# A change to a kernel

A Trainium2 kernel in Tile for eight cores. Each change is traced through the code before it is run; then its result is given, and at the end why.

## The inputs

From the reference program:

~~~python
kernel_name = 'mk_early_fusion_d1_tok_img1024_r4_171921'
~~~

The reference program's inputs, by name, type and shape, before any split over the cores:

~~~text
x: bfloat16 [16, 3, 112, 112]
txt: bfloat16 [16, 77, 256]
L0_tok_W: bfloat16 [256, 768]
L0_tok_b: bfloat16 [256]
L0_attn_W_attn: bfloat16 [3072, 256]
L0_attn_b_attn: bfloat16 [3072]
L0_attn_W_proj: bfloat16 [256, 1024]
L0_attn_b_proj: bfloat16 [256]
L0_ffn_in_proj_w: bfloat16 [4, 768, 256]
L0_ffn_in_proj_b: bfloat16 [4, 768]
L0_ffn_out_proj_w: bfloat16 [4, 256, 256]
L0_ffn_out_proj_b: bfloat16 [4, 256]
L0_ffn_ln1_w: bfloat16 [4, 256]
L0_ffn_ln1_b: bfloat16 [4, 256]
L0_ffn_lin1_w: bfloat16 [4, 1024, 256]
L0_ffn_lin1_b: bfloat16 [4, 1024]
L0_ffn_lin2_w: bfloat16 [4, 256, 1024]
L0_ffn_lin2_b: bfloat16 [4, 256]
L0_ffn_ln2_w: bfloat16 [4, 256]
L0_ffn_ln2_b: bfloat16 [4, 256]
L0_ffn_gate_w: bfloat16 [4, 256]
L0_ffn_gate_b: bfloat16 [4]
~~~

## The kernel

This version passes the check below. Parts that the changes do not touch are left out, as marked.

~~~python
from concourse import mybir
import concourse.bass as bass
BF = mybir.dt.bfloat16
F32 = mybir.dt.float32
U32 = mybir.dt.uint32
ACT = mybir.ActivationFunctionType
OP = mybir.AluOpType
ET = mybir.EngineType
T = 126
EPS = 1e-5
GROUP = [list(range(8))]
PAIRS = ("core_a", "core_b")
ALL8 = PAIRS + ("hbm",)
def input_shard_spec():
    return {
        "x": (ALL8, None, None, None),
        "txt": (ALL8, None, None),
        "L0_attn_W_proj": (None, ALL8),
        "L0_ffn_in_proj_w": (PAIRS, "hbm", None),
        "L0_ffn_out_proj_w": (PAIRS, None, "hbm"),
        "L0_ffn_lin1_w": (PAIRS, "hbm", None),
        "L0_ffn_lin2_w": (PAIRS, None, "hbm"),
    }
class Event:
    def __init__(self, t=None):
        self.t = t
def O(**c):
    return ("op", list(c.items()), False)
def N(**c):
    return ("op", list(c.items()), True)
class Cost(float):
    cols = None
def pe(cols, n=1, dyn=0):
    c = Cost(max(cols / 1950.0, n * 0.03, dyn * 0.107))
    c.cols = cols
    return c
class Proc:
    def __init__(self, gen, prio, t):
        self.gen, self.prio, self.ready, self.pend, self.eng, self.req = gen, prio, t, t, None, None
class Sched:
    def __init__(self, banks, filler):
        self.t = {e: 0.0 for e in "PAVG"}
        self.t["P"] = 0.8
        self.filler = filler
        self.recent = []
        self.free = [0.0] * banks
        self.procs = []
    def add(self, gen, prio=0, t=0.0):
        p = Proc(gen, prio, t)
        self.procs.append(p)
        self.step(p, None)
# ... lines 52 to 71 left out
    def start(self, p):
        r = p.req
        if r[0] == "wait":
            return None if r[1].t is None else (max(p.ready, r[1].t), 0, None)
        if r[0] == "bank":
# ... lines 77 to 83 left out
        return best
    def run(self):
        while self.procs:
            cand = [(self.start(p), p) for p in self.procs]
            cand = [(s, p) for s, p in cand if s is not None]
            assert cand, "nothing can run"
            lo = min(s[0] for s, _ in cand)
            s, p = min((x for x in cand if x[0][0] <= lo + 0.06), key=lambda x: (x[1].prio, x[0][0]))
            r = p.req
            if r[0] == "wait":
                p.ready = s[0]
                self.step(p, None)
            elif r[0] == "bank":
                p.ready = max(p.ready, self.free[r[1] - 1])
                del self.free[:r[1]]
                self.step(p, None)
            else:
                if s[2] == "P":
                    while s[0] - self.t["P"] > 0.3:
                        self.recent = [x for x in self.recent if x[0] > self.t["P"] - 3.4]
                        if sum(x[1] for x in self.recent) < 4400:
                            self.filler()
                            self.recent.append((self.t["P"], 512))
                            self.t["P"] += 0.27
                        else:
                            self.t["P"] += 0.1
                    c = getattr(s[1], "cols", None)
                    self.recent.append((s[0], s[1] * 1200 if c is None else c))
                end = s[0] + s[1]
                self.t[s[2]] = end
                p.eng = s[2]
                if r[2]:
                    p.pend = max(p.pend, end)
                else:
                    p.ready = end
                self.step(p, s[2])
class K:
    def __init__(self, tc, ins, outs):
        self.tc, self.nc, self.ins, self.out = tc, tc.nc, ins, outs[0]
    def loads(self):
        nc, sb, ins = self.nc, self.sb, self.ins
        sp, ac = nc.sync.dma_start, nc.scalar.dma_start
        self.xA = xA = sb.tile([42, 16, 112], BF, name="xA")
        sp(out=xA[:], in_=ins["x"].rearrange("b c (g p) w -> (b c g) p w", p=16))
        self.wtok = wtok = sb.tile([128, 2, 768], BF, name="wtok")
        ac(out=wtok[:], in_=ins["L0_tok_W"].rearrange("(c p) k -> p c k", p=128))
        self.raw = raw = sb.tile([128, 16, 256], BF, name="raw")
        wv = ins["L0_attn_W_attn"].rearrange("(s m p) d -> p s m d", s=3, p=128)
        rv = raw[:].rearrange("p (s m) d -> p s m d", s=2)
        rows = self.rows1
        self.txt = txt = sb.tile([77, 2, 256], BF, name="txt")
        sp(out=txt[:], in_=ins["txt"].rearrange("b t d -> t b d"))
        sp(out=rows[0:1, 0:256], in_=ins["L0_tok_b"].rearrange("(a d) -> a d", a=1))
        sp(out=rv[:, 0, 0:2, :], in_=wv[:, 0, 0:2, :])
        ac(out=rv[:, 1, 0:2, :], in_=wv[:, 1, 0:2, :])
        sp(out=self.bt[0:16], in_=ins["L0_attn_b_attn"].rearrange("(m p) -> m p", p=128)[0:16])
        sp(out=rv[:, 0, 2:8, :], in_=wv[:, 0, 2:8, :])
        ac(out=rv[:, 1, 2:8, :], in_=wv[:, 1, 2:8, :])
        sa = sb.tile([128, 4, 128], BF, name="sh_a")
        sp(out=sa[:, 2:4, :], in_=ins["L0_attn_W_proj"].rearrange("(o p) d -> p o d", p=128))
        pid = nc.sync.partition_id()
        sp(out=sa[:, 0:2, :].rearrange("p k d -> p (k d)"), in_=ins["L0_attn_W_attn"][bass.ds(pid * 128 + 2048, 128), :])
        sp(out=rows[0:1, 512:1536], in_=ins["L0_attn_b_attn"].rearrange("(a d) -> a d", a=1)[:, 2048:3072])
        si = sb.tile([128, 8, 128], BF, name="sh_i")
        sp(out=si[:, 0:6, :].rearrange("p (o k) d -> p o (k d)", k=2),
           in_=ins["L0_ffn_in_proj_w"].rearrange("e (o p) d -> p (e o) d", p=128))
        sp(out=si[:, 6:8, :], in_=ins["L0_ffn_out_proj_w"].rearrange("e (o p) d -> p (e o) d", p=128))
        s1 = sb.tile([128, 8, 128], BF, name="sh_1")
        sp(out=s1[:].rearrange("p (o k) d -> p o (k d)", k=2),
           in_=ins["L0_ffn_lin1_w"].rearrange("e (o p) d -> p (e o) d", p=128))
        s2 = sb.tile([128, 8, 128], BF, name="sh_2")
        sp(out=s2[:].rearrange("p (o k) d -> p o (k d)", k=4),
           in_=ins["L0_ffn_lin2_w"].rearrange("e (o p) d -> p (e o) d", p=128))
        self.sh = [sa, si, s1, s2]
        sp(out=rows[0:1, 256:512], in_=ins["L0_attn_b_proj"].rearrange("(a d) -> a d", a=1))
        self.gw = gw = sb.tile([4, 256], BF, name="gw")
        sp(out=gw[:], in_=ins["L0_ffn_gate_w"][:, :])
        self.gb = gb = sb.tile([1, 4], BF, name="gb")
        sp(out=gb[:], in_=ins["L0_ffn_gate_b"].rearrange("(a e) -> a e", a=1))
        er = self.erows
        for i, n in ((0, "L0_ffn_out_proj_b"), (1, "L0_ffn_lin2_b"), (3, "L0_ffn_ln2_b"), (4, "L0_ffn_ln2_w")):
            sp(out=er[i:i + 1, :], in_=ins[n].rearrange("e (a d) -> a e d", a=1))
        ib = ins["L0_ffn_in_proj_b"]
        sp(out=er[2:3, :].rearrange("a (e d) -> a e d", e=4), in_=ib.rearrange("e (m d) -> m e d", m=3)[2:3])
        tb = self.etab
        sp(out=tb[0:2], in_=ib.rearrange("e (m p) -> m e p", p=128)[0:2])
        sp(out=tb[8:16], in_=ins["L0_ffn_lin1_b"].rearrange("e (m p) -> m e p", p=128))
        sp(out=tb[16:18], in_=ins["L0_ffn_ln1_w"].rearrange("e (m p) -> m e p", p=128))
        sp(out=tb[18:20], in_=ins["L0_ffn_ln1_b"].rearrange("e (m p) -> m e p", p=128))
    def consts(self):
        nc, sb = self.nc, self.sb
        g, v = nc.gpsimd, nc.vector
        def tile(shape, dt, name):
            t = sb.tile(shape, dt, name=name)
            setattr(self, name, t)
            return t
        def sel(t, pattern, op, fill, base, cm):
            g.affine_select(out=t, in_=t, pattern=pattern, compare_op=op, fill=fill, base=base, channel_multiplier=cm)
# ... lines 182 to 204 left out
        colf = tile([128, 1], F32, "colf")
# ... lines 206 to 224 left out
        cz = tile([T, T], F32, "cz")
# ... lines 226 to 232 left out
        tmp = sb.tile([128, 4, 2], F32, name="partmp")
# ... lines 234 to 246 left out
        tile([T, 96], F32, "rz")
        tile([T, 8], F32, "es")
        tile([128, 2, 2, T], BF, "x2T")
        tile([128, 2, 2, T], BF, "hT")
        tile([128, 8, 2, 2, T], BF, "qk_")
        tile([128, 2, 2, 147], BF, "xT")
        tile([128, 6, 256], BF, "wT")
        tile([128, 4, 1024], BF, "wa")
        tile([128, 8, 512], BF, "wa2")
        tile([128, 8], F32, "gT")
        tile([1, 4], F32, "gbf")
    def mm(self, shape=(128, 512), dt=F32):
        return self.ps.tile(list(shape), dt, name="mm", tag="mm")
    def cp(self, e, out, in_):
        if e == "A":
            self.nc.scalar.copy(out=out, in_=in_)
        elif e == "V":
            self.nc.vector.tensor_copy(out=out, in_=in_)
        else:
            self.nc.gpsimd.tensor_copy(out=out, in_=in_)
    def mul(self, *a, **k):
        self.nc.tensor.matmul(*a, **k)
    def tr(self, out, in_):
        n = in_.partition_size()
        self.nc.tensor.transpose(out, in_, self.idb[0:n, 0:n])
    def sel(self, r, n):
        return self.idb[:, r:r + n].unsqueeze(2).to_broadcast([128, n, T])
    def wblock(self, blocks, out, ev):
        n = len(blocks)
        yield ("bank", 1)
        pt = self.mm((128, 1024), BF)
        for i in range(0, n, 4):
            yield O(P=pe(128, 1) * min(4, n - i))
            for j in range(i, min(n, i + 4)):
                self.tr(pt[:, j * 128:j * 128 + 128], blocks[j])
        e = yield O(V=0.6 * n / 8, A=0.9 * n / 8)
        self.cp(e, out, pt[:, 0:n * 128])
        yield ("free", 1)
        yield ("set", ev)
    def share(self, idx, order, name):
# ... lines 287 to 289 left out
        every = self.wa2 if name == "a" else self.sb.tile([128, 8, n], BF, name=f"w_{name}")
        if name != "a":
            setattr(self, "w" + name, every[:].rearrange("p r f -> p (r f)"))
        yield ("wait", self.dma["s" + name])
        mine = sh[:].rearrange("p a b -> p (a b)")
        yield from self.wblock([sh[:, b, :] for b in order], mine, Event())
# ... lines 296 to 299 left out
        if name == "a":
            yield ("wait", self.dma["wa"])
            yield ("set", self.ev["wv"])
    def image(self):
        nc, sb = self.nc, self.sb
        yield ("wait", self.dma["x"])
        xB = sb.tile([42, 2, 7, 128], BF, name="xB")
        for h in range(2):
# ... lines 308 to 321 left out
        for n in ("wtA", "wtB"):
            yield ("wait", self.ev[n])
        yield ("bank", 1)
        ph = self.mm((98, 256))
        yield O(P=pe(7 * 256))
# ... lines 327 to 330 left out
        xn = sb.tile([98, 256], BF, name="xni")
        yield from self.norm(ph[:], xn[:])
        yield N(A=0.28)
        self.hi = sb.tile([98, 256], BF, name="hi")
# ... lines 335 to 337 left out
        pt = self.mm((128, 2, 98), BF)
        yield O(P=0.12)
# ... lines 340 to 345 left out
    def text(self):
        nc, sb, w = self.nc, self.sb, self.work
        yield ("wait", self.dma["txt"])
        mv = w.tile([77, 2, 2], F32, name="mvt", bufs=1)
        for b in range(2):
            st = w.tile([T, 6], F32, name="st")
# ... lines 352 to 355 left out
        rs = w.tile([77, 2], F32, name="rst", bufs=1)
        yield O(A=0.19)
        nc.scalar.activation(out=rs[:], in_=mv[:, :, 1], func=ACT.Ln, bias=self.eps[0:77, :])
        yield O(A=0.1)
        nc.scalar.activation(out=rs[:], in_=rs[:], func=ACT.Exp, scale=-0.5)
        xn = sb.tile([77, 2, 256], BF, name="xnt")
        yield ("bank", 1)
        pt = self.mm((128, 2, 2, 78), BF)
# ... lines 364 to 374 left out
    def stats(self, src, cost=0.34):
        nc, w = self.nc, self.work
        n = src.partition_size()
        st = w.tile([T, 6], F32, name="st")
        yield O(V=cost)
        nc.vector.bn_stats(out=st[0:n], in_=src)
        mv = w.tile([T, 2], F32, name="mv")
        yield O(V=0.08)
        nc.vector.bn_aggr(out=mv[0:n], in_=st[0:n])
        rs = w.tile([T, 1], F32, name="rs")
        yield O(A=0.19)
        nc.scalar.activation(out=rs[0:n], in_=mv[0:n, 1:2], func=ACT.Ln, bias=self.eps[0:n, :])
        yield O(A=0.1)
        nc.scalar.activation(out=rs[0:n], in_=rs[0:n], func=ACT.Exp, scale=-0.5)
        return mv[0:n], rs[0:n]
    def norm(self, src, dst):
        mv, rs = yield from self.stats(src)
        yield O(V=0.45)
        self.nc.vector.tensor_scalar(out=dst, in0=src, scalar1=mv[:, 0:1], scalar2=rs, op0=OP.subtract, op1=OP.mult)
    def tables(self):
        nc = self.nc
        yield ("wait", self.dma["g"])
        yield ("bank", 1)
        pg = self.mm((128, 8), BF)
        yield O(P=0.1)
        for k in range(2):
            self.tr(pg[:, k * 4:k * 4 + 4], self.gw[:, k * 128:k * 128 + 128])
        yield O(V=0.08)
        nc.vector.tensor_copy(out=self.gT[:], in_=pg[:])
        yield ("free", 1)
        yield O(V=0.08)
        nc.vector.tensor_copy(out=self.gbf[:], in_=self.gb[:])
    def qk(self, c):
        nc = self.nc
        for n in ("hT", "tT", f"wa{c // 2}"):
            yield ("wait", self.ev[n])
        yield ("bank", 1)
        pq = self.mm((128, 2, 2 * T))
        for i in range(2):
            biased = i == 0 or c == 0
            yield O(P=pe(252 * (2 + biased)))
            if biased:
                self.mul(pq[:, i, :], lhsT=self.bt[:], rhs=self.idb[:, i * 8 + c:i * 8 + c + 1].to_broadcast([128, 2 * T]),
                         start=True, stop=False)
            for k in range(2):
                o = ((c % 2 * 2 + i) * 2 + k) * 128
                self.mul(pq[:, i, :], lhsT=self.wa[:, c // 2, o:o + 128], rhs=self.hT[:, k].rearrange("p b t -> p (b t)"),
                         start=(k == 0 and not biased), stop=(k == 1))
        e = yield O(A=0.48, V=0.6)
        self.cp(e, self.qk_[:, c].rearrange("p i b t -> p i (b t)"), pq[:])
        yield ("free", 1)
        yield ("set", self.ev[f"qk{c}"])
    def values(self, b):
        for n in ("hT", "tT", "wv"):
            yield ("wait", self.ev[n])
        for half in range(2):
            yield ("bank", 1)
            pv = self.mm((T, 512))
            yield O(P=pe(1536))
            o = half * 512
            self.mul(pv[:], lhsT=self.esel[:, 0, :], rhs=self.rows1[:, 512 + o:1024 + o], start=True, stop=False)
            for k in range(2):
                self.mul(pv[:], lhsT=self.hT[:, k, b, :], rhs=self.wa2[:, half * 4:half * 4 + 4, k * 128:k * 128 + 128],
                         start=False, stop=(k == 1))
            e = yield O(V=0.6, A=0.48)
            self.cp(e, self.vA[:, b, half * 8:half * 8 + 8, 0:64], pv[:].rearrange("p (h d) -> p h d", d=64))
            yield ("free", 1)
        yield ("set", self.ev[f"v{b}"])
    def mask(self, b):
        nc, sb, w = self.nc, self.sb, self.work
        yield ("wait", self.ev["qk0"])
        yield ("bank", 1)
        pb = self.mm((T, 2, T))
        yield O(P=0.2)
        self.mul(pb[:, 0, :], lhsT=self.qk_[0:64, 0, 0, b, :], rhs=self.qk_[0:64, 0, 1, b, :], start=True, stop=True)
        s0 = w.tile([T, T], F32, name="s0", bufs=2)
        yield O(V=0.2)
        nc.vector.scalar_tensor_tensor(out=s0[:], in0=pb[:, 0, :], scalar=0.0, in1=self.sl[:], op0=OP.max, op1=OP.mult)
        yield O(P=0.28)
        self.mul(pb[:, 1, :], lhsT=self.tri[:], rhs=s0[:], start=True, stop=True)
        ff = pb[:, 1, :]
        wk = w.tile([T, T], F32, name="wk", bufs=2)
        yield O(V=0.2)
        nc.vector.scalar_tensor_tensor(out=wk[:], in0=ff, scalar=-1.0, in1=self.neg[:], op0=OP.mult, op1=OP.add)
        ec = w.tile([T, T], F32, name="ec", bufs=2)
        yield N(A=0.16)
        nc.scalar.activation(out=ec[:], in_=ff, func=ACT.Exp, scale=-1.0)
        nff = sb.tile([T, T], F32, name=f"nff{b}")
        yield N(A=0.16)
        nc.scalar.activation(out=nff[:], in_=ff, func=ACT.Copy, scale=-1.0)
        nc.gpsimd.tensor_tensor(out=ec[:], in0=ec[:], in1=self.cz[:], op=OP.mult)
        yield ("free", 1)
        m8 = w.tile([T, 8], F32, name="m8", bufs=2)
# ... lines 468 to 472 left out
        keep = sb.tile([T, T], F32, name=f"keep{b}")
        yield O(V=0.2)
        nc.vector.scalar_tensor_tensor(out=keep[:], in0=wk[:], scalar=-2e38, in1=self.dg[:], op0=OP.is_lt, op1=OP.max)
        m = w.tile([T, T], BF, name="m", bufs=2)
        yield O(V=0.2)
        nc.vector.tensor_tensor(out=m[:], in0=keep[:], in1=ec[:], op=OP.mult)
        self.nff[b] = (nff, keep)
        yield ("bank", 1)
        pt = self.mm((T, T), BF)
        yield O(P=0.08)
        self.tr(pt[:], m[:])
        mT = self.mT[b] = sb.tile([T, T], BF, name=f"mT{b}")
        e = yield O(V=0.13, A=0.16)
        self.cp(e, mT[:], pt[:])
        yield ("free", 1)
        yield ("set", self.ev[f"m{b}"])
    def scores(self, b, g):
        nc = self.nc
        for c in range(4):
            yield ("wait", self.ev[f"qk{g * 4 + c}"])
        pT = self.pT[b][:, g]
        yield ("bank", 2)
        s = [self.mm((T, 4, T)) for _ in range(2)]
        yield O(P=0.6)
        for c in range(4):
            for r in range(2):
                rr = slice(r * 64, r * 64 + 64)
                self.mul(s[r][:, c, :], lhsT=self.qk_[rr, g * 4 + c, 1, b, :], rhs=self.qk_[rr, g * 4 + c, 0, b, :],
                         start=True, stop=True)
        for r in range(2):
            yield N(A=0.57)
            i = b * 4 + g * 2 + r
            nc.scalar.activation(out=pT[:, r], in_=s[r][:], func=ACT.Exp, scale=0.125, accum_out=self.es[:, i:i + 1])
        yield ("join",)
        yield ("free", 2)
        yield ("wait", self.ev[f"m{b}"])
        yield O(V=0.6)
        v = pT.rearrange("k r c q -> k (r c) q")
        nc.vector.tensor_tensor(out=v, in0=v, in1=self.mT[b][:].unsqueeze(1).to_broadcast([T, 8, T]), op=OP.mult)
        yield ("set", self.ev[f"p{b}{g}"])
    def attn(self, b):
        nc, w = self.nc, self.work
        pT = self.pT[b]
        yn = w.tile([T, 16, 64], BF, name="yn", bufs=2)
        yield ("wait", self.ev[f"v{b}"])
        for h0, n in ((0, 4), (4, 4), (8, 4), (12, 4)):
            yield ("wait", self.ev[f"p{b}{h0 // 8}"])
            yield ("bank", 1)
            py = self.mm((T, n, 65))
            yield O(P=pe(65 * n, 2 * n))
            for i in range(n):
                h = h0 + i
                self.mul(py[:, i, :], lhsT=pT[:, h // 8, h % 2, h % 8 // 2, :], rhs=self.vA[:, b, h, :], start=True, stop=True)
            rz = self.rz[:, b * 16 + h0:b * 16 + h0 + n]
            yield O(V=0.09)
            nc.vector.reciprocal(out=rz, in_=py[:, :, 64])
            yield O(V=0.34)
            nc.vector.tensor_tensor(out=yn[:, h0:h0 + n, :], in0=py[:, :, 0:64],
                                    in1=rz.unsqueeze(2).to_broadcast([T, n, 64]), op=OP.mult)
            yield ("free", 1)
        ynf = yn[:].rearrange("q h d -> q (h d)")
        yT = w.tile([128, 8, T], BF, name="yT", bufs=2)
        yield ("bank", 2)
        pt = self.mm((128, 8, T), BF)
        po = self.mm((T, 256))
        yield N(P=pe(768))
        self.mul(po[:], lhsT=self.esel[:, 0, :], rhs=self.rows1[:, 256:512], start=True, stop=False)
        self.mul(po[:], lhsT=self.shift[:], rhs=self.txt[:, b, :], start=False, stop=False)
        self.mul(po[:], lhsT=self.shI[:, b, :], rhs=self.hi[:], start=False, stop=False)
        for c0 in (0, 4):
            yield O(P=pe(512))
            for c in range(c0, c0 + 4):
                self.tr(pt[:, c, :], ynf[:, c * 128:c * 128 + 128])
            e = yield N(A=0.48, V=0.33)
            self.cp(e, yT[:, c0:c0 + 4], pt[:, c0:c0 + 4])
        yield ("join",)
        yield ("free", 1)
        yield O(P=pe(8 * 256))
        for c in range(8):
            self.mul(po[:], lhsT=yT[:, c, :], rhs=self.wa2[:, c, 256:512], start=False, stop=(c == 7))
        yield ("set", self.ev[f"po{b}"])
        h2 = self.h2[:, b, :]
        yield N(A=0.28)
        nc.scalar.copy(out=h2, in_=po[:])
        yield from self.norm(po[:], self.x[:, b, :])
        yield ("free", 1)
        yield ("add", self.gate(b))
        xb = w.tile([T, 256], BF, name="xb", bufs=2)
        e = yield O(A=0.27, V=0.2)
        self.cp(e, xb[:], self.x[:, b, :])
        yield ("bank", 1)
        pt = self.mm((128, 2, T), BF)
        yield O(P=0.15)
        for k in range(2):
            self.tr(pt[:, k, :], xb[:, k * 128:k * 128 + 128])
        e = yield O(A=0.27, V=0.2)
        self.cp(e, self.x2T[:, b], pt[:])
        yield ("free", 1)
        yield ("set", self.ev[f"x2T{b}"])
    def gate(self, b):
        nc, sb, w = self.nc, self.sb, self.work
        yield ("bank", 1)
        ps = self.mm((128, 16))
        yield O(P=0.5)
        for k in range(2):
            self.mul(ps[:, k:k + 1], lhsT=self.x[:, b, k * 128:k * 128 + 128], rhs=self.colf[0:T, :], start=True, stop=True)
        xm = w.tile([128, 2], F32, name="xm", bufs=2)
        yield O(V=0.08)
        nc.vector.tensor_scalar(out=xm[:], in0=ps[:, 0:2], scalar1=1.0 / T, scalar2=None, op0=OP.mult)
        yield O(P=0.4)
        for k in range(2):
            self.mul(ps[0:1, 4:8], lhsT=xm[:, k:k + 1], rhs=self.gT[:, k * 4:k * 4 + 4], start=(k == 0), stop=(k == 1))
        lg = w.tile([1, 8], F32, name="lg", bufs=2)
        nc.gpsimd.memset(lg[:, 4:8], -1e30)
        yield O(V=0.08)
        nc.vector.tensor_tensor(out=lg[:, 0:4], in0=ps[0:1, 4:8], in1=self.gbf[:], op=OP.add)
        mx = w.tile([1, 8], F32, name="mx", bufs=2)
        ix = sb.tile([1, 8], U32, name=f"ix{b}")
        yield O(V=0.16)
        nc.vector.max_with_indices(out_max=mx[:], out_indices=ix[:], in_=lg[:])
        yield ("add", self.gatew(b, mx, ps))
        if b == 0:
            yield ("wait", self.ev["po1"])
        yield O(P=1.9)
        self.exp_of[b] = [nc.values_load(ix[0:1, s:s + 1], engines=[ET.PE], min_val=0, max_val=3,
                                         skip_runtime_bounds_check_because="index of the largest of four") for s in range(2)]
        yield ("set", self.ev[f"e{b}"])
        offs = [nc.values_load(ix[0:1, s:s + 1], engines=[ET.SP], min_val=0, max_val=3,
                               skip_runtime_bounds_check_because="index of the largest of four") * 2048 for s in range(2)]
        for s in range(2):
            for i, src in enumerate((self.wl1, self.wl2)):
                nc.sync.dma_start(out=self.own[b * 2 + s][:, i * 2048:i * 2048 + 2048], in_=src[:, bass.ds(offs[s], 2048)])
            yield ("set", self.ev[f"w{b * 2 + s}"])
    def gatew(self, b, mx, ps):
        nc, sb, w = self.nc, self.sb, self.work
        ng = w.tile([1, 1], F32, name="ng", bufs=2)
        yield O(V=0.08)
        nc.vector.tensor_scalar(out=ng[:], in0=mx[:, 0:1], scalar1=-1.0, scalar2=None, op0=OP.mult)
        ge = w.tile([1, 4], F32, name="ge", bufs=2)
        gs = w.tile([1, 1], F32, name="gs", bufs=2)
        yield O(A=0.3)
        nc.scalar.activation(out=ge[:], in_=mx[:, 0:4], func=ACT.Exp, bias=ng[:], accum_out=gs[:])
        yield O(V=0.08)
        nc.vector.reciprocal(out=gs[:], in_=gs[:])
        yield O(V=0.14)
        nc.vector.tensor_scalar(out=ge[:, 0:2], in0=ge[:, 0:2], scalar1=gs[:], scalar2=None, op0=OP.mult)
        yield O(P=0.45)
        self.mul(ps[:, 8:10], lhsT=self.onesf[:], rhs=ge[:, 0:2], start=True, stop=True)
        gv = self.gv[b] = sb.tile([128, 2], F32, name=f"gv{b}")
        yield O(V=0.08)
        nc.vector.tensor_copy(out=gv[:], in_=ps[:, 8:10])
        yield ("free", 1)
        gl = w.tile([128, 2, T], BF, name="gl", bufs=2)
        for s in range(2):
            yield O(V=0.2)
            nc.vector.tensor_scalar(out=gl[:, s, :], in0=self.esel[:, 3, :], scalar1=gv[:, s:s + 1], scalar2=None, op0=OP.mult)
        yield ("wait", self.ev[f"e{b}"])
        yield ("bank", 1)
        pa = self.mm((T, 256))
        yield O(P=0.45)
        for s in range(2):
            self.mul(pa[:], lhsT=gl[:, s, :], rhs=self.erows[:, bass.ds(self.exp_of[b][s] * 256, 256)], start=(s == 0), stop=(s == 1))
        yield O(V=0.38)
        nc.vector.tensor_tensor(out=self.acc[:, b, :], in0=pa[:], in1=self.h2[:, b, :], op=OP.add)
        yield ("free", 1)
        yield ("set", self.ev[f"acc{b}"])
    def expert(self, b, slot):
        nc, sb, w = self.nc, self.sb, self.work
        yield ("wait", self.ev[f"x2T{b}"])
        yield ("wait", self.ev[f"e{b}"])
        e = self.exp_of[b][slot]
        base = e * 2048
        xT = self.x2T[:, b]
        tab = self.etab[:].rearrange("p e f -> p (e f)")[:, bass.ds(e * 128, 128)]
        row = self.erows[:, bass.ds(e * 256, 256)]
        yield ("bank", 1)
        pq = self.mm((128, 4, T))
        yield O(P=pe(1260, 9, 9))
        self.mul(pq[:, 0:2, :], lhsT=tab, rhs=self.sel(0, 2), start=True, stop=True)
        for m in range(4):
            for k in range(2):
                o = m // 3 * 1024 + k * 384 + m % 3 * 128
                self.mul(pq[:, m, :], lhsT=self.wi[:, bass.ds(base + o, 128)], rhs=xT[:, k, :],
                         start=(m >= 2 and k == 0), stop=(k == 1), skip_group_check=True)
        qm = w.tile([128, 2, 2, T], BF, name="qm")
        kT = w.tile([128, 2, T], BF, name="kf")
        for p in range(2):
            eng = yield N(A=0.36, V=0.4)
            if eng == "A":
                nc.scalar.activation(out=qm[:, p], in_=pq[:, 0:2, :], func=ACT.Identity, scale=self.par[:, p:p + 1])
            else:
                nc.vector.tensor_scalar(out=qm[:, p], in0=pq[:, 0:2, :], scalar1=self.par[:, p:p + 1], scalar2=None, op0=OP.mult)
        eng = yield N(A=0.27, V=0.33)
        self.cp(eng, kT[:], pq[:, 2:4, :])
        yield ("join",)
        yield ("free", 1)
        yield ("add", self.fvalues(b, slot, e, row), 10 + b * 2 + slot)
        pT = w.tile([T, 4, 4, T], BF, name="pT")
        for half in range(2):
            yield ("bank", 2)
            s = [self.mm((T, 4, T)) for _ in range(2)]
            yield O(P=0.5)
            for i in range(4):
                for r in range(2):
                    rr = slice((half * 2 + r) * 32, (half * 2 + r) * 32 + 32)
                    self.mul(s[r][:, i, :], lhsT=kT[rr, i // 2, :], rhs=qm[rr, i % 2, i // 2, :], start=True, stop=True)
            yield ("add", self.exps(pT, half, s, b * 2 + slot))
        for half in range(2):
            yield ("wait", self.ev[f"f{b * 2 + slot}{half}"])
        yield ("wait", self.ev[f"fv{b * 2 + slot}"])
        v = self.vF[:, b * 2 + slot]
        yield ("bank", 1)
        po = self.mm((T, 16, 17))
        yield O(P=0.9)
        for r in range(4):
            for c in range(2):
                for p in range(2):
                    h = c * 8 + r * 2 + p
                    self.mul(po[:, h, :], lhsT=pT[:, r, c * 2 + p, :], rhs=v[:, h, :], start=True, stop=True)
        i0 = 32 + (b * 2 + slot) * 16
        rz = self.rz[:, i0:i0 + 16]
        yield O(V=0.1)
        nc.vector.reciprocal(out=rz, in_=po[:, :, 16])
        on = w.tile([T, 16, 16], BF, name="on")
        yield O(V=0.36)
        nc.vector.tensor_tensor(out=on[:], in0=po[:, :, 0:16], in1=rz.unsqueeze(2).to_broadcast([T, 16, 16]), op=OP.mult)
        yield ("free", 1)
        yield ("bank", 1)
        pt = self.mm((128, 2, T), BF)
        onf = on[:].rearrange("q h d -> q (h d)")
        yield O(P=0.25)
        for k in range(2):
            self.tr(pt[:, k, :], onf[:, k * 128:k * 128 + 128])
        oT = w.tile([128, 2, T], BF, name="oT")
        eng = yield O(A=0.27, V=0.25)
        self.cp(eng, oT[:], pt[:])
        yield ("free", 1)
        yield ("bank", 1)
        pr = self.mm((T, 256))
        yield O(P=pe(1024, 5, 3))
        self.mul(pr[:], lhsT=self.esel[:, 0, :], rhs=row, start=True, stop=False)
        for k in range(2):
            self.mul(pr[:, k * 128:k * 128 + 128], lhsT=xT[:, k, :], rhs=self.idb[:], start=False, stop=False)
        for k in range(2):
            self.mul(pr[:], lhsT=oT[:, k, :], rhs=self.wi[:, bass.ds(base + k * 1024 + 768, 256)], start=False, stop=(k == 1))
        n1 = w.tile([T, 256], BF, name="n1")
        yield from self.norm(pr[:], n1[:])
        yield ("free", 1)
        yield ("bank", 1)
        pt = self.mm((128, 512), BF)
        p1 = pt[:, 0:2 * T].rearrange("p (k t) -> p k t", k=2)
        yield O(P=0.25)
        for k in range(2):
            self.tr(p1[:, k, :], n1[:, k * 128:k * 128 + 128])
        x1 = w.tile([128, 2, T], BF, name="x1")
        nw = self.nw[b * 2 + slot]
        for k in range(2):
            eng = yield N(V=0.3, A=0.3)
            if eng == "A":
                nc.scalar.activation(out=x1[:, k, :], in_=p1[:, k, :], func=ACT.Identity, scale=nw[:, 8 + k:9 + k],
                                     bias=nw[:, 10 + k:11 + k])
            else:
                nc.vector.tensor_scalar(out=x1[:, k, :], in0=p1[:, k, :], scalar1=nw[:, 8 + k:9 + k], scalar2=nw[:, 10 + k:11 + k],
                                        op0=OP.mult, op1=OP.add)
        yield ("join",)
        yield ("free", 1)
        f = w.tile([128, 8, T], BF, name="f")
        own = self.own[b * 2 + slot]
        yield ("wait", self.ev[f"w{b * 2 + slot}"])
        for half in range(2):
            yield ("bank", 1)
            pf = self.mm((128, 4, T))
            for j in range(4):
                yield O(P=pe(2 * T, 2))
                for k in range(2):
                    o = half * 1024 + k * 512 + j * 128
                    self.mul(pf[:, j, :], lhsT=own[:, o:o + 128], rhs=x1[:, k, :], start=(k == 0), stop=(k == 1))
            yield ("add", self.relu(f, half, pf, b * 2 + slot))
        yield ("bank", 1)
        p2 = self.mm((T, 2, 256))
        yield O(P=pe(768, 4, 2))
        self.mul(p2[:, 1, :], lhsT=self.esel[:, 4, :], rhs=row, start=True, stop=True)
        self.mul(p2[:, 0, :], lhsT=self.esel[:, 1, :], rhs=row, start=True, stop=False)
        for k in range(2):
            self.mul(p2[:, 0, k * 128:k * 128 + 128], lhsT=x1[:, k, :], rhs=self.idb[:], start=False, stop=False)
        for half in range(2):
            yield ("wait", self.ev[f"r{b * 2 + slot}{half}"])
            yield O(P=pe(1024, 4))
            for c in range(half * 4, half * 4 + 4):
                self.mul(p2[:, 0, :], lhsT=f[:, c, :], rhs=own[:, 2048 + c * 256:2304 + c * 256], start=False, stop=(c == 7))
        mv, rs = yield from self.stats(p2[:, 0, :])
        rg = w.tile([T, 1], F32, name="rg")
        yield ("wait", self.ev[f"acc{b}"])
        yield O(V=0.08)
        nc.vector.tensor_tensor(out=rg[:], in0=rs[:], in1=self.gv[b][0:T, slot:slot + 1], op=OP.mult)
        t = w.tile([T, 256], F32, name="t")
        yield O(V=0.4)
        nc.vector.tensor_scalar(out=t[:], in0=p2[:, 0, :], scalar1=mv[:, 0:1], scalar2=rg[:], op0=OP.subtract, op1=OP.mult)
        u = w.tile([T, 256], F32, name="u")
        yield O(V=0.4)
        nc.vector.tensor_tensor(out=u[:], in0=t[:], in1=p2[:, 1, :], op=OP.mult)
        yield ("free", 1)
        if slot:
            yield ("wait", self.ev[f"a{b}"])
        dst = self.res[0:T, b, :] if slot else self.acc[:, b, :]
        eng = yield O(G=0.45, V=0.35)
        (nc.gpsimd if eng == "G" else nc.vector).tensor_tensor(out=dst, in0=u[:], in1=self.acc[:, b, :], op=OP.add)
        if not slot:
            yield ("set", self.ev[f"a{b}"])
    def exps(self, pT, half, s, i):
        for r in range(2):
            yield N(A=0.48)
            self.nc.scalar.activation(out=pT[:, half * 2 + r], in_=s[r][:], func=ACT.Exp, scale=0.25)
        yield ("free", 2)
        yield ("set", self.ev[f"f{i}{half}"])
    def relu(self, f, half, pf, i):
        nc = self.nc
        nw = self.nw[i]
        for j in range(4):
            c = half * 4 + j
            eng = yield N(A=0.26, V=0.27)
            if eng == "A":
                nc.scalar.activation(out=f[:, c, :], in_=pf[:, j, :], func=ACT.Relu, bias=nw[:, c:c + 1])
            else:
                nc.vector.tensor_scalar(out=f[:, c, :], in0=pf[:, j, :], scalar1=nw[:, c:c + 1], scalar2=0.0, op0=OP.add, op1=OP.max)
        yield ("join",)
        yield ("free", 1)
        yield ("set", self.ev[f"r{i}{half}"])
    def fvalues(self, b, slot, e, row):
        nc, w = self.nc, self.work
        xT = self.x2T[:, b]
        yield ("bank", 1)
        pv = self.mm((128, 512))
        yield O(P=pe(772, 4, 4))
        self.mul(pv[0:T, 0:256], lhsT=self.esel[:, 2, :], rhs=row, start=True, stop=False)
        for k in range(2):
            self.mul(pv[0:T, 0:256], lhsT=xT[:, k, :], rhs=self.wi[:, bass.ds(e * 2048 + 1024 + k * 384 + 128, 256)],
                     start=False, stop=(k == 1))
        self.mul(pv[:, 256:268], lhsT=self.etab[:].rearrange("p e f -> p (e f)")[:, bass.ds(e * 128, 128)], rhs=self.idb[:, 8:20],
                 start=True, stop=True)
        v = self.vF[:, b * 2 + slot]
        eng = yield O(V=0.35, A=0.3)
        self.cp(eng, v[:, :, 0:16], pv[0:T, 0:256].rearrange("k (h d) -> k h d", d=16))
        nw = self.nw[b * 2 + slot] = w.tile([128, 12], F32, name="nw")
        yield O(V=0.08)
        nc.vector.tensor_copy(out=nw[:], in_=pv[:, 256:268])
        yield ("free", 1)
        yield ("set", self.ev[f"fv{b * 2 + slot}"])
    def body(self):
        sb = self.sb
        self.dma = {k: Event(t) for k, t in dict(x=2.5, wt=3.9, txt=3.4, w0=4.7, w1=7.3, sa=8.5, si=9.3, sl1=10.2, sl2=11.0,
                                                 g=13.0, wa=15.0).items()}
        names = ["hT", "tT", "wtA", "wtB", "wv", "v0", "v1", "m0", "m1", "p00", "p01", "p10", "p11", "x2T0", "x2T1",
                 "e0", "e1", "acc0", "acc1", "a0", "a1", "po0", "po1", "w0", "w1", "w2", "w3"]
        names += [f"wa{i}" for i in range(4)] + [f"qk{i}" for i in range(8)] + [f"fv{i}" for i in range(4)]
        names += [f"{a}{i}{h}" for a in "fr" for i in range(4) for h in range(2)]
        self.ev = {n: Event() for n in names}
        self.nff, self.mT, self.exp_of, self.gv, self.nw = {}, {}, {}, {}, {}
        self.pT = [self.work.tile([T, 2, 2, 4, T], BF, name="pT") for _ in range(2)]
        dummy = self.pw.tile([128, 512], F32, name="warm")
        def filler():
            self.mul(dummy[:], lhsT=self.wz[:, 0:128], rhs=self.wz[:], start=True, stop=True)
        flat = [self.raw[:].rearrange("p m d -> p (m d)"), self.wa[:].rearrange("p g d -> p (g d)"),
                self.wa2[:].rearrange("p r d -> p (r d)"), self.sb.tile([128, 4096], BF, name="own3")[:]]
        self.own = [flat[0], flat[1], flat[2], flat[3]]
        S = Sched(7, filler)
        def after(d, gen):
            yield ("wait", self.dma[d])
            yield from gen
        S.add(self.image(), 0)
        S.add(self.text(), 0.2)
        wt = [self.wtok[:, i % 2, i // 2 * 128:i // 2 * 128 + 128] for i in range(12)]
        wT = self.wT[:].rearrange("p a b -> p (a b)")
        S.add(after("wt", self.wblock(wt[0:8], wT[:, 0:1024], self.ev["wtA"])), 0)
        S.add(after("wt", self.wblock(wt[8:12], wT[:, 1024:1536], self.ev["wtB"])), 0)
        for g in range(4):
            blk = [self.raw[:, i * 8 + c, k * 128:k * 128 + 128] for c in (2 * g, 2 * g + 1) for i in range(2) for k in range(2)]
            S.add(after("w0" if g == 0 else "w1", self.wblock(blk, self.wa[:, g, :], self.ev[f"wa{g}"])), 2 + g * 0.1)
        S.add(self.tables(), 7)
        for i, (order, name) in enumerate(([[0, 1, 2, 3], "a"], ([0, 2, 4, 1, 3, 5, 6, 7], "i"),
                                           ([0, 2, 4, 6, 1, 3, 5, 7], "l1"), ([0, 4, 1, 5, 2, 6, 3, 7], "l2"))):
            S.add(self.share(i, order, name), 1.5 + i * 0.1)
        S.add(self.qk(0), 1)
        for b in range(2):
            S.add(self.mask(b), 1.1 + b * 0.1)
        for c in range(1, 8):
            S.add(self.qk(c), 3)
        for b in range(2):
            S.add(self.values(b), 5 + b * 0.1)
            for g in range(2):
                S.add(self.scores(b, g), 4 + b + g * 0.1)
            S.add(self.attn(b), 3 + b * 0.5)
            for s in range(2):
                S.add(self.expert(b, s), 10 + b * 2 + s)
        S.run()
        self.est = dict(S.t)
        print("EST", self.est, sorted((round(e.t, 1), n) for n, e in self.ev.items()))
    def run(self):
        nc, tc = self.nc, self.tc
        with tc.sbuf_pool(name="sb", bufs=1) as sb, tc.sbuf_pool(name="work", bufs=4) as work, \
                tc.psum_pool(name="ps", bufs=7) as ps, tc.psum_pool(name="pw", bufs=1) as pw:
            self.sb, self.work, self.ps, self.pw = sb, work, ps, pw
            with tc.manual_schedule(engines={ET.PE, ET.DVE, ET.Activation}):
                self.consts()
                self.loads()
                self.body()
            every = self.raw[:].rearrange("p m d -> p (m d)")[:, 0:4096].rearrange("p (r f) -> p r f", r=8)
            with tc.collective(replica_groups=GROUP, shared_outs=[every], sems=1, stream="out") as cc:
                (recv,) = cc.sems
                cc.remote_dma_broadcast_einops(every, self.res[:].rearrange("p b d -> p (b d)"), remote_sem=recv,
                                               repeat="R p f -> S p R f")
                cc.wait_inc(recv, 16, acquire=[every])
            ov = self.out.rearrange("(r b) t d -> t r b d", b=2)
            ev = every[0:T].rearrange("p r (b d) -> p r b d", b=2)
            nc.sync.dma_start(out=ov[:, 0:4], in_=ev[:, 0:4])
            nc.scalar.dma_start(out=ov[:, 4:8], in_=ev[:, 4:8])
def kernel(tc, ins, outs):
    K(tc, ins, outs).run()
~~~

## The check

Each version is built for the chip and then run in the instruction-level simulator with its race detector on. The run must end, and the outputs must be finite and agree with the reference within bounds. A version can fail by a data race, a semaphore race, a deadlock, NaN or inf, wrong values, a read of memory that it has not written, or a refusal by the build. The simulator fills memory that was never written with NaN and refuses most reads of bytes that still belong to an earlier tile. Tile gives a tile its slot at its first write; tiles of one tag take their slots in the order in which the code first writes them, while other ready work may be reordered; a deadlock over slots is found when the kernel is built. The race detector takes semaphore waits and drains, with what follows from them, as order. Queue order serves between TensorE's matmuls and transposes, except in the row-tile case below; on another engine it does not order a compute instruction's write after an earlier compute instruction's read, whatever the distance. It also counts as data races, when nothing orders them, two engines on one PSUM bank and 32-partition quadrant, reads included; two matmuls from different row tiles of one tiling mode into one bank and quadrant; and two Pool instructions in which different Q7 cores both read or both write the same 16 partitions, the cores being counted from each operand's start partition. A wait on an engine's compute instruction covers its earlier compute instructions. Most reads of SBUF or PSUM bytes last written under another tensor's name are refused, padding included.

## Change 1, to the kernel above

~~~diff
--- before.py
+++ after.py
@@ -491,6 +491,13 @@
         for c in range(4):
             yield ("wait", self.ev[f"qk{g * 4 + c}"])
         pT = self.pT[b][:, g]
+        if self.safe:
+            for r in range(2):
+                rr = slice(r * 64, r * 64 + 64)
+                yield from self.safe_p(pT[:, r], [(self.qk_[rr, g * 4 + c, 0, b, :], self.qk_[rr, g * 4 + c, 1, b, :])
+                                                  for c in range(4)], 0.125, self.nff[b][0])
+            yield ("set", self.ev[f"p{b}{g}"])
+            return
         yield ("bank", 2)
         s = [self.mm((T, 4, T)) for _ in range(2)]
         yield O(P=0.6)
@@ -510,6 +517,34 @@
         v = pT.rearrange("k r c q -> k (r c) q")
         nc.vector.tensor_tensor(out=v, in0=v, in1=self.mT[b][:].unsqueeze(1).to_broadcast([T, 8, T]), op=OP.mult)
         yield ("set", self.ev[f"p{b}{g}"])
+    def safe_p(self, out, qk, scale, bias):
+        nc, w = self.nc, self.work
+        yield ("bank", 5)
+        s = self.mm((T, 4, T))
+        yield O(P=0.4)
+        for i, (q, k) in enumerate(qk):
+            self.mul(s[:, i, :], lhsT=q, rhs=k, start=True, stop=True)
+        t = w.tile([T, 4, T], F32, name="sf_t", bufs=1)
+        mx = w.tile([T, 4], F32, name="sf_m", bufs=1)
+        yield O(V=0.6)
+        nc.vector.tensor_scalar(out=t[:], in0=s[:], scalar1=scale, scalar2=None, op0=OP.mult)
+        if bias is not None:
+            yield O(V=0.6)
+            nc.vector.tensor_tensor(out=t[:], in0=t[:], in1=bias[:].unsqueeze(1).to_broadcast([T, 4, T]), op=OP.add)
+        yield O(V=0.6)
+        nc.vector.reduce_max(out=mx[:], in_=t[:], axis=mybir.AxisListType.X)
+        yield O(V=0.6)
+        nc.vector.tensor_tensor(out=t[:], in0=t[:], in1=mx[:].unsqueeze(2).to_broadcast([T, 4, T]), op=OP.subtract)
+        p = w.tile([T, 4, T], BF, name="sf_p", bufs=1)
+        yield O(A=0.5)
+        nc.scalar.activation(out=p[:], in_=t[:], func=ACT.Exp)
+        pt = self.mm((T, 4, 128), BF)
+        yield O(P=0.4)
+        for i in range(4):
+            self.tr(pt[:, i, 0:T], p[:, i, :])
+        yield O(V=0.4)
+        nc.vector.tensor_copy(out=out, in_=pt[:, :, 0:T])
+        yield ("free", 5)
     def attn(self, b):
         nc, w = self.nc, self.work
         pT = self.pT[b]
@@ -530,6 +565,7 @@
             nc.vector.tensor_tensor(out=yn[:, h0:h0 + n, :], in0=py[:, :, 0:64],
                                     in1=rz.unsqueeze(2).to_broadcast([T, n, 64]), op=OP.mult)
             yield ("free", 1)
+        yield ("set", self.ev[f"y{b}"])
         ynf = yn[:].rearrange("q h d -> q (h d)")
         yT = w.tile([128, 8, T], BF, name="yT", bufs=2)
         yield ("bank", 2)
@@ -587,11 +623,11 @@
         yield O(V=0.08)
         nc.vector.tensor_tensor(out=lg[:, 0:4], in0=ps[0:1, 4:8], in1=self.gbf[:], op=OP.add)
         mx = w.tile([1, 8], F32, name="mx", bufs=2)
-        ix = sb.tile([1, 8], U32, name=f"ix{b}")
+        ix = self.ix[b]
         yield O(V=0.16)
         nc.vector.max_with_indices(out_max=mx[:], out_indices=ix[:], in_=lg[:])
         yield ("add", self.gatew(b, mx, ps))
-        if b == 0:
+        if b == 0 and not self.safe:
             yield ("wait", self.ev["po1"])
         yield O(P=1.9)
         self.exp_of[b] = [nc.values_load(ix[0:1, s:s + 1], engines=[ET.PE], min_val=0, max_val=3,
@@ -618,7 +654,7 @@
         nc.vector.tensor_scalar(out=ge[:, 0:2], in0=ge[:, 0:2], scalar1=gs[:], scalar2=None, op0=OP.mult)
         yield O(P=0.45)
         self.mul(ps[:, 8:10], lhsT=self.onesf[:], rhs=ge[:, 0:2], start=True, stop=True)
-        gv = self.gv[b] = sb.tile([128, 2], F32, name=f"gv{b}")
+        gv = self.gv[b]
         yield O(V=0.08)
         nc.vector.tensor_copy(out=gv[:], in_=ps[:, 8:10])
         yield ("free", 1)
@@ -654,8 +690,8 @@
                 o = m // 3 * 1024 + k * 384 + m % 3 * 128
                 self.mul(pq[:, m, :], lhsT=self.wi[:, bass.ds(base + o, 128)], rhs=xT[:, k, :],
                          start=(m >= 2 and k == 0), stop=(k == 1), skip_group_check=True)
-        qm = w.tile([128, 2, 2, T], BF, name="qm")
-        kT = w.tile([128, 2, T], BF, name="kf")
+        qm = w.tile([128, 2, 2, T], BF, name="qm", bufs=3)
+        kT = w.tile([128, 2, T], BF, name="kf", bufs=3)
         for p in range(2):
             eng = yield N(A=0.36, V=0.4)
             if eng == "A":
@@ -669,6 +705,12 @@
         yield ("add", self.fvalues(b, slot, e, row), 10 + b * 2 + slot)
         pT = w.tile([T, 4, 4, T], BF, name="pT")
         for half in range(2):
+            if self.safe:
+                for r in (half * 2, half * 2 + 1):
+                    rr = slice(r * 32, r * 32 + 32)
+                    yield from self.safe_p(pT[:, r], [(qm[rr, i % 2, i // 2, :], kT[rr, i // 2, :]) for i in range(4)], 0.25, None)
+                yield ("set", self.ev[f"f{b * 2 + slot}{half}"])
+                continue
             yield ("bank", 2)
             s = [self.mm((T, 4, T)) for _ in range(2)]
             yield O(P=0.5)
@@ -693,7 +735,8 @@
         rz = self.rz[:, i0:i0 + 16]
         yield O(V=0.1)
         nc.vector.reciprocal(out=rz, in_=po[:, :, 16])
-        on = w.tile([T, 16, 16], BF, name="on")
+        yield ("set", self.ev[f"z{b * 2 + slot}"])
+        on = w.tile([T, 16, 16], BF, name="on", bufs=3)
         yield O(V=0.36)
         nc.vector.tensor_tensor(out=on[:], in0=po[:, :, 0:16], in1=rz.unsqueeze(2).to_broadcast([T, 16, 16]), op=OP.mult)
         yield ("free", 1)
@@ -703,7 +746,7 @@
         yield O(P=0.25)
         for k in range(2):
             self.tr(pt[:, k, :], onf[:, k * 128:k * 128 + 128])
-        oT = w.tile([128, 2, T], BF, name="oT")
+        oT = w.tile([128, 2, T], BF, name="oT", bufs=3)
         eng = yield O(A=0.27, V=0.25)
         self.cp(eng, oT[:], pt[:])
         yield ("free", 1)
@@ -715,7 +758,8 @@
             self.mul(pr[:, k * 128:k * 128 + 128], lhsT=xT[:, k, :], rhs=self.idb[:], start=False, stop=False)
         for k in range(2):
             self.mul(pr[:], lhsT=oT[:, k, :], rhs=self.wi[:, bass.ds(base + k * 1024 + 768, 256)], start=False, stop=(k == 1))
-        n1 = w.tile([T, 256], BF, name="n1")
+        yield ("set", self.ev[f"o{b * 2 + slot}"])
+        n1 = w.tile([T, 256], BF, name="n1", bufs=3)
         yield from self.norm(pr[:], n1[:])
         yield ("free", 1)
         yield ("bank", 1)
@@ -724,7 +768,7 @@
         yield O(P=0.25)
         for k in range(2):
             self.tr(p1[:, k, :], n1[:, k * 128:k * 128 + 128])
-        x1 = w.tile([128, 2, T], BF, name="x1")
+        x1 = w.tile([128, 2, T], BF, name="x1", bufs=3)
         nw = self.nw[b * 2 + slot]
         for k in range(2):
             eng = yield N(V=0.3, A=0.3)
@@ -736,7 +780,7 @@
                                         op0=OP.mult, op1=OP.add)
         yield ("join",)
         yield ("free", 1)
-        f = w.tile([128, 8, T], BF, name="f")
+        f = w.tile([128, 8, T], BF, name="f", bufs=3)
         own = self.own[b * 2 + slot]
         yield ("wait", self.ev[f"w{b * 2 + slot}"])
         for half in range(2):
@@ -765,10 +809,10 @@
         yield ("wait", self.ev[f"acc{b}"])
         yield O(V=0.08)
         nc.vector.tensor_tensor(out=rg[:], in0=rs[:], in1=self.gv[b][0:T, slot:slot + 1], op=OP.mult)
-        t = w.tile([T, 256], F32, name="t")
+        t = w.tile([T, 256], F32, name="t", bufs=2)
         yield O(V=0.4)
         nc.vector.tensor_scalar(out=t[:], in0=p2[:, 0, :], scalar1=mv[:, 0:1], scalar2=rg[:], op0=OP.subtract, op1=OP.mult)
-        u = w.tile([T, 256], F32, name="u")
+        u = w.tile([T, 256], F32, name="u", bufs=2)
         yield O(V=0.4)
         nc.vector.tensor_tensor(out=u[:], in0=t[:], in1=p2[:, 1, :], op=OP.mult)
         yield ("free", 1)
@@ -822,18 +866,21 @@
         sb = self.sb
         self.dma = {k: Event(t) for k, t in dict(x=2.5, wt=3.9, txt=3.4, w0=4.7, w1=7.3, sa=8.5, si=9.3, sl1=10.2, sl2=11.0,
                                                  g=13.0, wa=15.0).items()}
-        names = ["hT", "tT", "wtA", "wtB", "wv", "v0", "v1", "m0", "m1", "p00", "p01", "p10", "p11", "x2T0", "x2T1",
-                 "e0", "e1", "acc0", "acc1", "a0", "a1", "po0", "po1", "w0", "w1", "w2", "w3"]
-        names += [f"wa{i}" for i in range(4)] + [f"qk{i}" for i in range(8)] + [f"fv{i}" for i in range(4)]
+        names = ["hT", "tT", "wtA", "wtB", "wv"] + [f"wa{i}" for i in range(4)] + [f"qk{i}" for i in range(8)]
+        names += [f"{a}{b}" for a in ("v", "m", "p0", "p1", "x2T", "e", "acc", "a", "po", "y") for b in range(2)]
+        names += [f"{a}{i}" for a in ("fv", "w", "z", "o") for i in range(4)]
         names += [f"{a}{i}{h}" for a in "fr" for i in range(4) for h in range(2)]
         self.ev = {n: Event() for n in names}
-        self.nff, self.mT, self.exp_of, self.gv, self.nw = {}, {}, {}, {}, {}
+        self.nff, self.mT, self.exp_of, self.nw = {}, {}, {}, {}
+        self.ix = [self.sb.tile([1, 8], U32, name=f"ix{b}") for b in range(2)]
+        self.gv = [self.sb.tile([128, 2], F32, name=f"gv{b}") for b in range(2)]
+        self.safe = False
         self.pT = [self.work.tile([T, 2, 2, 4, T], BF, name="pT") for _ in range(2)]
         dummy = self.pw.tile([128, 512], F32, name="warm")
         def filler():
             self.mul(dummy[:], lhsT=self.wz[:, 0:128], rhs=self.wz[:], start=True, stop=True)
         flat = [self.raw[:].rearrange("p m d -> p (m d)"), self.wa[:].rearrange("p g d -> p (g d)"),
-                self.wa2[:].rearrange("p r d -> p (r d)"), self.sb.tile([128, 4096], BF, name="own3")[:]]
+                self.sb.tile([128, 4096], BF, name="own2")[:], self.sb.tile([128, 4096], BF, name="own3")[:]]
         self.own = [flat[0], flat[1], flat[2], flat[3]]
         S = Sched(7, filler)
         def after(d, gen):
@@ -859,14 +906,70 @@
             S.add(self.qk(c), 3)
         for b in range(2):
             S.add(self.values(b), 5 + b * 0.1)
+        S.add(self.guard(), 9)
+        self.layers(S)
+        self.est = dict(S.t)
+        print("EST", self.est, sorted((round(e.t, 1), n) for n, e in self.ev.items()))
+    def layers(self, S):
+        for b in range(2):
             for g in range(2):
                 S.add(self.scores(b, g), 4 + b + g * 0.1)
             S.add(self.attn(b), 3 + b * 0.5)
             for s in range(2):
                 S.add(self.expert(b, s), 10 + b * 2 + s)
         S.run()
-        self.est = dict(S.t)
-        print("EST", self.est, sorted((round(e.t, 1), n) for n, e in self.ev.items()))
+    def guard(self):
+        nc, sb = self.nc, self.sb
+        ok = sb.tile([T, 104], F32, name="ok")
+        def inside(src, c0, n, lo, hi):
+            if lo is not None:
+                yield O(V=0.13)
+                nc.vector.tensor_scalar(out=ok[:, c0:c0 + n], in0=src, scalar1=lo, scalar2=None, op0=OP.is_ge)
+                yield O(V=0.13)
+                nc.vector.scalar_tensor_tensor(out=ok[:, c0:c0 + n], in0=src, scalar=hi, in1=ok[:, c0:c0 + n], op0=OP.is_le,
+                                               op1=OP.mult)
+            else:
+                yield O(V=0.13)
+                nc.vector.tensor_scalar(out=ok[:, c0:c0 + n], in0=src, scalar1=hi, scalar2=None, op0=OP.is_le)
+        for b in range(2):
+            yield ("wait", self.ev[f"y{b}"])
+        yield from inside(self.rz[:, 0:32], 0, 32, 1e-16, 1e13)
+        yield from inside(self.es[:], 96, 8, None, 1e13)
+        for i in range(4):
+            yield ("wait", self.ev[f"z{i}"])
+        yield from inside(self.rz[:, 32:96], 32, 64, 1e-30, 1e26)
+        for i in range(4):
+            yield ("wait", self.ev[f"o{i}"])
+        yield ("bank", 1)
+        pk = self.mm((1, 104))
+        yield O(P=0.25)
+        self.mul(pk[:], lhsT=self.colf[0:T, :], rhs=ok[:], start=True, stop=True)
+        cnt = sb.tile([1, 1], F32, name="cnt")
+        yield O(V=0.2)
+        nc.vector.reduce_sum(out=cnt[:], in_=pk[:], axis=mybir.AxisListType.X)
+        yield ("free", 1)
+        cnti = sb.tile([1, 1], U32, name="cnti")
+        yield O(V=0.08)
+        nc.vector.tensor_copy(out=cnti[:], in_=cnt[:])
+        yield O(P=1.4)
+        self.fine = nc.values_load(cnti[0:1, 0:1], min_val=0, max_val=T * 104,
+                                   skip_runtime_bounds_check_because="a count of T * 104 comparisons")
+    def fallback(self):
+        nc = self.nc
+        self.safe = True
+        for e in self.ev.values():
+            e.t = 0.0
+        for n in [f"{a}{b}" for a in ("p0", "p1", "x2T", "e", "acc", "a", "po", "y") for b in range(2)] + \
+                [f"{a}{i}" for a in ("fv", "w", "z", "o") for i in range(4)] + \
+                [f"{a}{i}{h}" for a in "fr" for i in range(4) for h in range(2)]:
+            self.ev[n].t = None
+        for b in range(2):
+            nff, keep = self.nff[b]
+            nc.vector.tensor_tensor(out=keep[:], in0=keep[:], in1=self.cz[:], op=OP.mult)
+            nc.vector.tensor_tensor(out=nff[:], in0=nff[:], in1=keep[:], op=OP.mult)
+            nc.vector.tensor_scalar(out=keep[:], in0=keep[:], scalar1=-1.0, scalar2=1e30, op0=OP.add, op1=OP.mult)
+            nc.vector.tensor_tensor(out=nff[:], in0=nff[:], in1=keep[:], op=OP.add)
+        self.layers(Sched(7, lambda: None))
     def run(self):
         nc, tc = self.nc, self.tc
         with tc.sbuf_pool(name="sb", bufs=1) as sb, tc.sbuf_pool(name="work", bufs=4) as work, \
@@ -876,6 +979,8 @@
                 self.consts()
                 self.loads()
                 self.body()
+                with tc.If(self.fine < T * 104):
+                    self.fallback()
             every = self.raw[:].rearrange("p m d -> p (m d)")[:, 0:4096].rearrange("p (r f) -> p r f", r=8)
             with tc.collective(replica_groups=GROUP, shared_outs=[every], sems=1, stream="out") as cc:
                 (recv,) = cc.sems
~~~

### Trace

1. The hunks, in order.
 - `scores`: a `self.safe` branch that calls `safe_p` and returns.
 - `safe_p`: new. Tag "mm" twice, tags sf_t, sf_m and sf_p with bufs=1.
 - `attn`: sets event y{b}.
 - `gate`: ix comes from `self.ix`; the po1 wait is skipped when safe.
 - `gatew`: gv comes from `self.gv`.
 - `expert`: bufs=3 on qm, kf, on, oT, n1, x1, f; bufs=2 on t, u; a safe branch; events z and o.
 - `body`: names rebuilt, ix and gv allocated, own[2] moved from wa2 to a new tile own2, `guard` added, layers split out.
 - `guard`: ok [126,104], one mm bank, cnt, cnti, a register load.
 - `fallback`: resets events, edits keep and nff, reruns layers.
 - `run`: `tc.If(self.fine < T * 104)`.

2. Event names. Do all sets and waits still have an entry? The pattern f"{a}{b}" with "p0" and "p1" gives p00, p01, p10, p11; "po", "acc", "a", "e", "x2T", "v", "m", "y" each give two; "fv", "w", "z", "o" give four; f and r give eight each. wv, wtA, wtB, wa0..3 and qk0..7 remain. No lookup is missing.

3. own[2]. The main pass formerly let expert 2's weights overwrite wa2. The fallback reruns `rhs=self.wa2[:, c, 256:512]` in attn, so wa2 must survive, and own2 does that. own2 is [128,4096] BF, written by two DMAs of 2048 columns, columns 0:2048 and 2048:4096. Reads reach 2048 + 7*256 + 256 = 4096. All bytes are written first. raw and wa remain own[0] and own[1]; the layers rerun does not call qk, so neither is needed in its old role.

4. Space per partition. Added: own2 8192, sf_t 4*126*4 = 2016, sf_p 1008, sf_m 16, ok 416 and two scalars, about 11.7 KB before padding. Saved: one slot each of qm 1008, kf 504, on 512, oT 504, n1 512, x1 504, f 2016, and two each of t and u at 1024, in all 9656. Growth is about 2 KB. The base cannot be formed, since parts of consts are left out.

5. Guard coverage. ok columns: 0:32 from rz[:, 0:32], 96:104 from es, 32:96 from rz[:, 32:96]; all 104 are written. es column i = b*4 + g*2 + r runs 0..7 through `accum_out`, before attn reaches y{b}, because attn waits for p{b}0 and p{b}1. rz: attn writes b*16 + h0 .. +4, so 0..31; experts write 32 + i*16, so 32..95, and z{i} follows each reciprocal. Every read has a writer.

6. Guard operands. The lhsT is colf[0:126], [126,1] F32, the rhs ok [126,104] F32, the output [1,104] in one bank. colf's fill is left out, but `gate` uses it to sum x and scales by 1/T, so ones is implied. The count is exact in fp32: 13104. `reduce_sum` gives [1,1], then a copy to U32. The load has no engine list, so all engines get the branch value. max_val 13104 includes the full count. The If body runs only below it, so finite values in range skip the fallback.

7. Does the branch load block its own producer? It is emitted after the DVE copy that writes cnti. That copy depends on pk, and pk on ok, all emitted earlier. An in-order engine stopping at the load waits only for earlier work.

8. Shapes in `safe_p`. s is (126,4,126) F32, 2016 bytes, one bank. lhsT=q and rhs=k give queries on partitions and keys on the free axis; reduce over X gives [126,4]. nff is [126,126] in the same orientation as s0, whose lhsT is also the q index 0. p is [126,4,126]; each transpose gives [126,126] into pt[:, i, 0:T], and pt has T partitions with 256-byte blocks. The copy [126,4,126] matches pT[:, r] in both callers: [:, g] of [T,2,2,4,T] then r, and [T,4,4,T] then r. DVE reads one PSUM operand per instruction.

9. Row tiles. In `scores` all four matmuls of one s use rows r*64..r*64+63; in expert all four use r*32..r*32+31. One bank therefore sees a single row tile. The next user of that slot waits for the evacuation. The Trainium skill's PSUM page has different row tiles of one bank collide; that case does not occur here.

10. Banks in the fallback scheduler: can `("bank", 5)` starve? 7 banks. Two safe_p cannot coexist, 5+5 > 7, so bufs=1 on sf_t is used serially. Holders: gate's ps is freed by gatew before its e{b} wait; attn takes banks after its p waits; expert frees pq before safe_p and takes po after its f waits; p2 waits only on relu and acc. No holder waits on a safe_p. The real tiles number two per five reserved. The po1 wait is skipped in safe mode.

11. Tag pT, pool bufs=4. `self.pT` makes two tiles, the main experts four. Previously the first two died after attn. Now `safe_p` writes self.pT[b] inside the If, so both stay live through it, leaving two slots for four main experts. Is that a cycle? Slots come from a free pool, so expert 2 can take expert 0's slot once its po matmuls have read it; the slots of self.pT are not demanded. The question becomes code order: are expert 0's po matmuls emitted before expert 2's first exps? Experts 0 and 1 start at e0, after po1. Expert 2 also needs x2T1 and e1: after po1 come a norm near 1.2 us, the gate chain near 1.5 us, then a 1.9 us PE load, then pq and scores, so exps around 7 us. Expert 0 needs pq 0.96, scaling about 0.8, two score groups and four exps of 0.48, about 5 us, with priority 10 against 12. The margin is real but not proven, since `step` and part of `start` are left out.

12. The other reductions, same question. With bufs=3 only expert 3 waits for an earlier release; with bufs=2, t is read by u at once and u by the final add. Slot 1's add waits for a{b}, set by slot 0, which is ahead in priority. Expert 3's f, about 8 us into its own run, comes after expert 0's f is read, by a similar margin.

13. Other tiles that cross the If. ix and gv are now allocated once, so repeated bufs=1 allocations under the same name are avoided. nff and keep are single named sb tiles. yn, yT, xb, gl and nw are fresh allocations whose earlier uses end in the main pass. exp_of is reassigned before e{b} is set again, so no main-pass register is read inside. `keep*cz`, `nff*keep` and `(keep-1)*1e30` are ordered DVE operations with same-start SBUF inputs. res is complete before the collective, on either branch.

14. Weighing. The operands, coverage and bank arithmetic close. The riskiest new access is the write of self.pT inside the If, which keeps two of four pT slots occupied; the free-pool assignment and expert 0's priority close it, with a residual chance of a slot deadlock at build. Next come the unprinted space total and register pressure. The forecast is a pass.

Verdict before the run: it passes the check (chance of passing: 69 in 100).

### Result

The version deadlocked.

~~~text
concourse.bass_interp.DeadlockException: Deadlock detected!
Tile qm_1989 (needed by I-1998, InstActivation from kernel.py::698) is waiting for a slot of tag 'qm' (without tag= or offset=, a tile's tag is its name) of pool 'work' (bufs=3); all of that tag's slots are held by qm_1756, qm_1801, qm_1966.
If the tiles on a line above must be live at the same time, raise bufs= for their tag or give some of them another tag.
Core 0, ins I-1999, InstActivation from kernel.py::698 deadlocked waiting for instruction I-1998, InstActivation from kernel.py::698 to start in instruction I-1999
Core 0, ins I-2001, InstTensorCopy from kernel.py::262 deadlocked waiting for instruction I-1999, InstActivation from kernel.py::698 to start in instruction I-2001
Core 0, ins I-2015, InstTensorCopy from kernel.py::262 deadlocked waiting for instruction I-2001, InstTensorCopy from kernel.py::262 to start in instruction I-2015
Core 0, ins I-2017, InstActivation from kernel.py::540 deadlocked waiting for instruction I-2015, InstTensorCopy from kernel.py::262 to start in instruction I-2017
Core 0, ins I-2019, InstTensorCopy from kernel.py::862 deadlocked waiting for instruction I-2015, InstTensorCopy from kernel.py::262 to complete in instruction I-2019
Core 0, ins I-2020, InstTensorCopy from kernel.py::264 deadlocked waiting for instruction I-2019, InstTensorCopy from kernel.py::862 to start in instruction I-2020
Core 0, ins I-2022, InstMatmult from kernel.py::271 deadlocked waiting for instruction I-2017, InstActivation from kernel.py::540 to complete in instruction I-2022
Core 0, ins I-2023, InstMatmult from kernel.py::271 deadlocked waiting for instruction I-2017, InstActivation from kernel.py::540 to complete in instruction I-2023
Core 0, ins I-2023, InstMatmult from kernel.py::271 deadlocked waiting for instruction I-2022, InstMatmult from kernel.py::271 to start in instruction I-2023
Core 0, ins I-2024, InstMatmult from kernel.py::271 deadlocked waiting for in
~~~

## Trying a fix

The message says that `qm_1989` wants one of three `qm` slots, held by `qm_1756`, `qm_1801` and `qm_1966`. I-2017, behind it, is from line 540, the Exp in `safe_p`, so the pass is the fallback. There `("bank", 5)` of seven runs all `safe_p` calls singly, and the calls of `scores`, with lower priority numbers, come before most of the experts'. So x2T1 is set early, and expert 3 needs only one bank to emit its `qm` writes. No earlier expert has then emitted its last score matmul. Those matmuls lie behind I-1998 through the in-order engines. `bufs=3` set it off; `kf` has the same fault. A repair can order the experts' emission in the fallback. Waiting for the previous expert's `o` event also covers `on` and `oT`, and needs no unprinted space. The message is cut.

~~~diff
--- before.py
+++ after.py
@@ -677,4 +677,6 @@
         yield ("wait", self.ev[f"x2T{b}"])
         yield ("wait", self.ev[f"e{b}"])
+        if self.safe and b * 2 + slot:
+            yield ("wait", self.ev[f"o{b * 2 + slot - 1}"])
         e = self.exp_of[b][slot]
         base = e * 2048
~~~

In the fallback an expert emits its first write only after its predecessor's last read of `qm`, `kf`, `pT`, `on` and `oT`, so one slot of each suffices for the experts, that of `pT` beside the two that `self.pT` keeps. Tails using `n1`, `x1` and `f` are likely finished during the next expert's four `safe_p` calls. The wait holds no bank, and `o0` to `o3` are reset and set again, so it adds no cycle. Space is unchanged. Register pressure or a race inside the If may still be hidden. Chance of passing: 73 in 100.

The patched version passed the check.

The run confirms that ordering the experts by `o` in the fallback ends the deadlock, and that no further fault stops the check; the patched version was not run on a chip. The emission order given before the patch rests partly on left-out lines of `Sched`; the message itself prints only the three held slots and what waits behind I-1998. It is also not printed whether the simulator took the `If` arm: if the count was full, the pass shows that the fallback builds, and nothing of its values or races. It does not show whether the waits on `o0` to `o2` are each needed. The patch cures the fault but orders more than three slots require, giving up the overlap of one expert's first part with its predecessor's. Four slots of `qm` and `kf` would be another place, untried and at an unprinted space total.

## Why change 1 failed

The rule comes from the message and from the slot rule stated under the check: a slot frees only after its owner's last read, and when all of a tag's slots are held, the last read of at least one holder must not lie behind the write that needs a slot on engines kept in program order. Before the change `qm` had one slot per expert (pool default 4), and there was no fallback whose `safe_p` calls go one at a time.

On a chip. The build stops while the instructions are being ordered, so no program exists and nothing reaches a chip.

The trace in hindsight. Step 12 went wrong: "With bufs=3 only expert 3 waits for an earlier release". That is true within one pass, but the wait was tested only on `f`, with main-pass times; `qm`, the earliest of the reduced tags, was not followed in either pass. Step 11's "about 5 us" for expert 0 is a main-pass figure too, with plain exps of 0.48 and a start after po1, which `gate` does not wait for in safe mode; the step did not ask its question again for the fallback. There one `safe_p` costs 0.4 + 3 × 0.6 + 0.5 + 0.4 + 0.4 = 3.5 for an expert, which has no bias, so an expert's four calls cost 14. Also, `scores` for b=1 has a priority of about 5, ahead of expert 0's 10, for the same five banks. Those printed costs and priorities would have shown that expert 3's `qm` write could come before expert 0's last score matmul.

Step 10 asked only about bank holders. "No holder waits on a safe_p" leaves out slot holders: `qm` is held across four `safe_p` calls. Step 14 then ranked the write of `self.pT` as the riskiest and left the cut `bufs=` off its list; that ranking was wrong. The `pT` risk of steps 11 and 14 did not appear in the message. The patched version keeps those allocations and passes, so no deadlock over them arises there.

To carry over. When a change cuts `bufs=` below the number of generators that can hold a tile of the tag at once, or adds a pass with another emission order, work out that order for every pass. For each tag with fewer slots than such generators, check that some holder's last read is emitted before the write that needs its slot, on engines kept in program order.
